# Ordering of the second-layer state-space scan on the Vector engine, which shares one buffer between its input product and its states, beside the gated MLP pipeline

A Trainium2 kernel in raw Bass, reviewed for correctness before it was run.

## The reference

~~~python
import numpy as np
import jax
import jax.numpy as jnp
def _softmax(x, axis=-1):
    return jax.nn.softmax(x, axis=axis)
def _gelu(x):
    return jax.nn.gelu(x, approximate=True)
def _silu(x):
    return jax.nn.silu(x)
def _sigmoid(x):
    return jax.nn.sigmoid(x)
def _layernorm(x, axis=-1, eps=1e-05):
    m = jnp.mean(x, axis=axis, keepdims=True)
    v = jnp.var(x, axis=axis, keepdims=True)
    return (x - m) / jnp.sqrt(v + eps)
def _scatter_add(tgt, idx, src, axis=0):
    return tgt.at[idx].add(src)
def _segment_sum(src, seg, n):
    return jax.ops.segment_sum(src, seg, n)
kernel_name = 'mk_prb_d2_jaxref_r8_d37282'
def setup_inputs(seed: int=0):
    np.random.seed(seed)
    _w = jnp.asarray
    def _L0_attn_setup():
        import jax, jax.numpy as jnp
        import numpy as np
        TOPK = 32
        NEG = -1e+30
        def hadamard(x):
            d = x.shape[-1]
            shape = x.shape
            x = x.reshape(-1, d)
            h = 1
            while h < d:
                x = x.reshape(-1, d // (2 * h), 2, h)
                a, b = (x[:, :, 0, :], x[:, :, 1, :])
                x = jnp.stack([a + b, a - b], axis=2).reshape(-1, d)
                h *= 2
            return (x * d ** (-0.5)).reshape(shape)
        key = jax.random.key(seed)
        ks = jax.random.split(key, 8)
        D, S, B = (256, 256, 1)
        Hi, Di, H, hd = (16, 128, 16, 128)
        w = 0.02
        return {'x': jax.random.normal(ks[0], (B, S, D), jnp.float32), 'wq_idx': jax.random.normal(ks[1], (D, Hi * Di), jnp.float32) * w, 'wk_idx': jax.random.normal(ks[2], (D, Di), jnp.float32) * w, 'w_iw': jax.random.normal(ks[3], (D, Hi), jnp.float32) * w, 'wq': jax.random.normal(ks[4], (D, H * hd), jnp.float32) * w, 'wk': jax.random.normal(ks[5], (D, hd), jnp.float32) * w, 'wv': jax.random.normal(ks[6], (D, hd), jnp.float32) * w, 'wo': jax.random.normal(ks[7], (H * hd, D), jnp.float32) * w}
    _L0_attn_in = _L0_attn_setup()
    def _L0_ffn_setup():
        import jax, jax.numpy as jnp
        import numpy as np
        B, S, D, H, E, TOP_K = (4, 256, 256, 512, 8, 2)
        key = jax.random.key(seed)
        k0, k1, k2, k3, k4 = jax.random.split(key, 5)
        scale = 0.02
        return {'hidden_states': jax.random.normal(k0, (B, S, D), jnp.float32), 'w_router': jax.random.normal(k1, (D, E), jnp.float32) * scale, 'w_gate': jax.random.normal(k2, (E, D, H), jnp.float32) * scale, 'w_up': jax.random.normal(k3, (E, D, H), jnp.float32) * scale, 'w_down': jax.random.normal(k4, (E, H, D), jnp.float32) * scale}
    _L0_ffn_in = _L0_ffn_setup()
    def _L1_attn_setup():
        import jax, jax.numpy as jnp
        import numpy as np
        import math
        D_MODEL = 128
        D_STATE = 16
        D_INNER = 256
        DT_RANK = 64
        DT_MIN, DT_MAX = (0.001, 0.1)
        BATCH, SEQ_LEN = (4, 512)
        key = jax.random.key(seed)
        k_x, k_wx, k_wdt, k_dt = jax.random.split(key, 4)
        x = jax.random.normal(k_x, (BATCH, SEQ_LEN, D_INNER), dtype=jnp.float32)
        A_log = jnp.log(jnp.tile(jnp.arange(1, D_STATE + 1, dtype=jnp.float32), (D_INNER, 1)))
        D_skip = jnp.ones((D_INNER,), dtype=jnp.float32)
        W_x = jax.random.normal(k_wx, (D_INNER, DT_RANK + 2 * D_STATE), dtype=jnp.float32) / math.sqrt(D_INNER)
        W_dt = jax.random.normal(k_wdt, (DT_RANK, D_INNER), dtype=jnp.float32) / math.sqrt(DT_RANK)
        dt_init = jnp.exp(jax.random.uniform(k_dt, (D_INNER,), dtype=jnp.float32) * (math.log(DT_MAX) - math.log(DT_MIN)) + math.log(DT_MIN))
        b_dt = dt_init + jnp.log(-jnp.expm1(-dt_init))
        return {'x': x, 'A_log': A_log, 'D_skip': D_skip, 'W_x': W_x, 'W_dt': W_dt, 'b_dt': b_dt}
    _L1_attn_in = _L1_attn_setup()
    def _L1_ffn_setup():
        import jax, jax.numpy as jnp
        import numpy as np
        def _sparsify_2to4(h):
            B, S, I = h.shape
            g = h.reshape(B, S, I // 4, 4)
            a = jnp.abs(g)
            _, idx = jax.lax.top_k(a, 2)
            pos = jnp.arange(4)
            mask = (pos == idx[..., 0:1]) | (pos == idx[..., 1:2])
            return (g * mask.astype(g.dtype)).reshape(B, S, I)
        key = jax.random.key(seed)
        k1, k2, k3, k4 = jax.random.split(key, 4)
        B, S, H, I = (4, 256, 256, 1024)
        x = jax.random.normal(k1, (B, S, H), dtype=jnp.float32)
        w_gate = jax.random.normal(k2, (H, I), dtype=jnp.float32) / np.sqrt(H)
        w_up = jax.random.normal(k3, (H, I), dtype=jnp.float32) / np.sqrt(H)
        w_down = jax.random.normal(k4, (I, H), dtype=jnp.float32) / np.sqrt(I)
        return {'x': x, 'w_gate': w_gate, 'w_up': w_up, 'w_down': w_down}
    _L1_ffn_in = _L1_ffn_setup()
    _d = {'L0_attn_x': _L0_attn_in['x'], 'L0_attn_wq_idx': _L0_attn_in['wq_idx'], 'L0_attn_wk_idx': _L0_attn_in['wk_idx'], 'L0_attn_w_iw': _L0_attn_in['w_iw'], 'L0_attn_wq': _L0_attn_in['wq'], 'L0_attn_wk': _L0_attn_in['wk'], 'L0_attn_wv': _L0_attn_in['wv'], 'L0_attn_wo': _L0_attn_in['wo'], 'L0_ffn_w_router': _L0_ffn_in['w_router'], 'L0_ffn_w_gate': _L0_ffn_in['w_gate'], 'L0_ffn_w_up': _L0_ffn_in['w_up'], 'L0_ffn_w_down': _L0_ffn_in['w_down'], 'L1_attn_A_log': _L1_attn_in['A_log'], 'L1_attn_D_skip': _L1_attn_in['D_skip'], 'L1_attn_W_x': _L1_attn_in['W_x'], 'L1_attn_W_dt': _L1_attn_in['W_dt'], 'L1_attn_b_dt': _L1_attn_in['b_dt'], 'L1_ffn_w_gate': _L1_ffn_in['w_gate'], 'L1_ffn_w_up': _L1_ffn_in['w_up'], 'L1_ffn_w_down': _L1_ffn_in['w_down']}
    _x0 = _d['L0_attn_x']
    _d['L0_attn_x'] = jax.random.normal(jax.random.fold_in(jax.random.key(seed), 1), (2, 512, 256), dtype=_x0.dtype)
    del _x0
    return _d
def reference(L0_attn_x, L0_attn_wq_idx, L0_attn_wk_idx, L0_attn_w_iw, L0_attn_wq, L0_attn_wk, L0_attn_wv, L0_attn_wo, L0_ffn_w_router, L0_ffn_w_gate, L0_ffn_w_up, L0_ffn_w_down, L1_attn_A_log, L1_attn_D_skip, L1_attn_W_x, L1_attn_W_dt, L1_attn_b_dt, L1_ffn_w_gate, L1_ffn_w_up, L1_ffn_w_down):
    def _L0_attn_ref(x, wq_idx, wk_idx, w_iw, wq, wk, wv, wo):
        import jax, jax.numpy as jnp
        import numpy as np
        TOPK = 32
        NEG = -1e+30
        def hadamard(x):
            d = x.shape[-1]
            shape = x.shape
            x = x.reshape(-1, d)
            h = 1
            while h < d:
                x = x.reshape(-1, d // (2 * h), 2, h)
                a, b = (x[:, :, 0, :], x[:, :, 1, :])
                x = jnp.stack([a + b, a - b], axis=2).reshape(-1, d)
                h *= 2
            return (x * d ** (-0.5)).reshape(shape)
        B, S, D = x.shape
        Di = wk_idx.shape[-1]
        Hi = w_iw.shape[-1]
        hd = wk.shape[-1]
        H = wq.shape[-1] // hd
        qi = hadamard((x @ wq_idx).reshape(B, S, Hi, Di))
        ki = hadamard(x @ wk_idx)
        iw = x @ w_iw
        logits = jax.nn.relu(jnp.einsum('bthd,bsd->bhts', qi, ki))
        I = jnp.einsum('bth,bhts->bts', iw, logits)
        t = jnp.arange(S)
        causal = t[None, :, None] >= t[None, None, :]
        I = jnp.where(causal, I, NEG)
        vals, idx = jax.lax.top_k(I, TOPK)
        valid = vals > NEG / 2
        q = (x @ wq).reshape(B, S, H, hd)
        k = x @ wk
        v = x @ wv
        gather = jax.vmap(lambda kk, ii: kk[ii])
        k_sel, v_sel = (gather(k, idx), gather(v, idx))
        scores = jnp.einsum('bthd,btkd->bhtk', q, k_sel) * hd ** (-0.5)
        scores = jnp.where(valid[:, None], scores, NEG)
        p = jax.nn.softmax(scores, axis=-1)
        o = jnp.einsum('bhtk,btkd->bthd', p, v_sel)
        return o.reshape(B, S, H * hd) @ wo
    def _L0_ffn_ref(hidden_states, w_router, w_gate, w_up, w_down):
        import jax, jax.numpy as jnp
        import numpy as np
        B, S, D, H, E, TOP_K = (4, 256, 256, 512, 8, 2)
        x = hidden_states.reshape(-1, hidden_states.shape[-1])
        T = x.shape[0]
        logits = x @ w_router
        probs = jax.nn.softmax(logits.astype(jnp.float32), axis=-1)
        rw, sel = jax.lax.top_k(probs, TOP_K)
        rw = rw / jnp.sum(rw, axis=-1, keepdims=True)
        rw = rw.astype(x.dtype)
        combine = jnp.zeros((T, E), x.dtype).at[jnp.arange(T)[:, None], sel].set(rw)
        out = jnp.zeros_like(x)
        for e in range(E):
            g = jax.nn.silu(x @ w_gate[e]) * (x @ w_up[e])
            y = g @ w_down[e]
            out = out + combine[:, e:e + 1] * y
        return out.reshape(hidden_states.shape)
    def _L1_attn_ref(x, A_log, D_skip, W_x, W_dt, b_dt):
        import jax, jax.numpy as jnp
        import numpy as np
        import math
        D_MODEL = 128
        D_STATE = 16
        D_INNER = 256
        DT_RANK = 64
        DT_MIN, DT_MAX = (0.001, 0.1)
        BATCH, SEQ_LEN = (4, 512)
        N = D_STATE
        xp = jnp.einsum('bld,de->ble', x, W_x)
        dt_low = xp[..., :DT_RANK]
        B_proj = xp[..., DT_RANK:DT_RANK + N]
        C_proj = xp[..., DT_RANK + N:]
        dt = jax.nn.softplus(jnp.einsum('blr,rd->bld', dt_low, W_dt) + b_dt)
        A = -jnp.exp(A_log)
        def step(h, inp):
            dt_t, Bp_t, C_t, x_t = inp
            dA = jnp.exp(dt_t[..., None] * A)
            h = dA * h + (dt_t * x_t)[..., None] * Bp_t[:, None, :]
            y = jnp.einsum('bdn,bn->bd', h, C_t)
            return (h, y)
        h0 = jnp.zeros((x.shape[0], D_INNER, N), dtype=x.dtype)
        xs = (jnp.swapaxes(dt, 0, 1), jnp.swapaxes(B_proj, 0, 1), jnp.swapaxes(C_proj, 0, 1), jnp.swapaxes(x, 0, 1))
        _, ys = jax.lax.scan(step, h0, xs)
        y = jnp.swapaxes(ys, 0, 1) + x * D_skip
        return y
    def _L1_ffn_ref(x, w_gate, w_up, w_down):
        import jax, jax.numpy as jnp
        import numpy as np
        def _sparsify_2to4(h):
            B, S, I = h.shape
            g = h.reshape(B, S, I // 4, 4)
            a = jnp.abs(g)
            _, idx = jax.lax.top_k(a, 2)
            pos = jnp.arange(4)
            mask = (pos == idx[..., 0:1]) | (pos == idx[..., 1:2])
            return (g * mask.astype(g.dtype)).reshape(B, S, I)
        h = jax.nn.silu(jnp.einsum('bsh,hi->bsi', x, w_gate)) * jnp.einsum('bsh,hi->bsi', x, w_up)
        h_sparse = _sparsify_2to4(h)
        return jnp.einsum('bsi,ih->bsh', h_sparse, w_down)
    x = L0_attn_x
    xn = _layernorm(x, axis=-1)
    x = x + _L0_attn_ref(xn, L0_attn_wq_idx, L0_attn_wk_idx, L0_attn_w_iw, L0_attn_wq, L0_attn_wk, L0_attn_wv, L0_attn_wo) + _L0_ffn_ref(xn, L0_ffn_w_router, L0_ffn_w_gate, L0_ffn_w_up, L0_ffn_w_down)
    xn = _layernorm(x, axis=-1)
    x = x + _L1_attn_ref(xn, L1_attn_A_log, L1_attn_D_skip, L1_attn_W_x, L1_attn_W_dt, L1_attn_b_dt) + _L1_ffn_ref(xn, L1_ffn_w_gate, L1_ffn_w_up, L1_ffn_w_down)
    return x
_drawn_inputs = setup_inputs
def setup_inputs(seed=0):
    import zlib
    import numpy as np
    out = dict(_drawn_inputs(seed))
    spreads = {'L1_attn_D_skip': (1.0, 0.2)}
    factors = {'L0_attn_wq': 6.885,
     'L0_attn_wk': 6.742,
     'L0_ffn_w_router': 3.038,
     'L0_ffn_w_gate': 2.711,
     'L0_ffn_w_up': 2.687,
     'L0_ffn_w_down': 2.686}
    for name, (base, spread) in spreads.items():
        noise = np.random.default_rng([zlib.crc32(name.encode()), seed]).standard_normal(out[name].shape)
        drawn = base * np.exp(spread * noise) if base else spread * noise
        out[name] = jnp.asarray(drawn.astype(out[name].dtype))
    for name, factor in factors.items():
        out[name] = (out[name] * factor).astype(out[name].dtype)
    return out
~~~

## The kernel before

This version failed with a data race:

~~~text
RaceCondition: Single-core race (core 0)
WRITE(dbx) without proper synchronization with prior op READ(dbx) which is DVE instruction #1166, but this WRITE is only synchronized with DVE instructions through #1165.
Prior Instruction I-5762 : DVE TensorTensor wait:S[z_y_add]>=R[DVE_tmp_5749] out=[dt.float32@hc_set:[[4096, 128], [1, 2048]]] in=[dt.float32@dbx_set:[[2048, 128], [1, 2048]], dt.float32@index_set+1024:[[4096, 128], [0, 2], [1, 1024]]] op=AluOpType.mult  update:S[z_hc]++1
Current Instruction I-5775 : DVE TensorTensor wait:S[z_bc1]>=R[DVE_tmp_5743] out=[dt.float32@dbx_set:[[2048, 128], [1, 2048]]] in=[dt.float32@xdt_set:[[2048, 128], [1, 2048]], dt.float32@index_set+2048:[[4096, 128], [0, 2], [1, 1024]]] op=AluOpType.mult  update:S[z_dbx]++1
~~~

Parts that the change does not touch are left out, as marked.

~~~python
from contextlib import ExitStack
import concourse.bass as bass
from concourse import mybir
F32 = mybir.dt.float32
F32R = mybir.dt.float32r
BF16 = mybir.dt.bfloat16
U32 = mybir.dt.uint32
I32 = mybir.dt.int32
ALU = mybir.AluOpType
ACT = mybir.ActivationFunctionType
AX = mybir.AxisListType
P = 128
NEG = -1e30
TAKEN = -3e38
EPS = 1e-5
def pipeline(eng, n, unroll, front, back):
    front(0, 0)
    with eng.Fori(0, n // unroll - 1) as i:
        for r in range(unroll):
            front(i * unroll + (r + 1), (r + 1) % unroll)
            back(i * unroll + r, r)
    base = n - unroll
# ... lines 23 to 32 left out
def two_layers(nc, x, wq_idx, wk_idx, w_iw, wq, wk, wv, wo, w_router, e_weights,
               a_log, d_skip, w_x, w_dt, b_dt, f_weights, out):
    NB, S, D = x.shape
    KD = D // P
    TOK = NB * S
    NT = TOK // P
    TB = S // P
    DI = wk_idx.shape[1]
    HI = w_iw.shape[1]
    HD = wk.shape[1]
    H = wq.shape[1] // HD
    SCALE = float(HD) ** -0.5
    NE, _, WE = e_weights.shape
    HE = WE // (3 * KD)
    HC = HE // P
    PICKS = 2
    BLOCKS = PICKS * TOK // P + NE
    assert (PICKS * TOK + NE * (P - 1)) // P <= BLOCKS
    NS = a_log.shape[1]
    R = w_dt.shape[0]
    FI = f_weights.shape[1] // (3 * KD)
    FC = FI // P
    TOPK = 32
# ... lines 56 to 58 left out
    slots_dram = nc.dram_tensor("slots_scratch", [BLOCKS * P, D], F32).ap()
    y_dram = nc.dram_tensor("y_scratch", [BLOCKS * P, D], F32).ap()
    bc_dram = nc.dram_tensor("bc_scratch", [2, NS, TOK], F32).ap()
    with ExitStack() as top:
        def sem(name):
            return top.enter_context(nc.semaphore(name))
        def sb_in(ctx):
            def sb(name, shape, dt=F32):
                return ctx.enter_context(nc.sbuf_tensor(name, shape, dt))
            return sb
        sb = sb_in(top)
        ps = top.enter_context(nc.psum_tensor("ps", [P, 8, 512], F32))
# ... lines 71 to 120 left out
        EW_PARTS = 4
# ... lines 122 to 127 left out
        NV = HD + HI + NE
        with ExitStack() as c:
# ... lines 130 to 192 left out
            NCONST = NE + 3 + NT + BLOCKS
# ... lines 194 to 376 left out
        with ExitStack() as c:
# ... lines 378 to 383 left out
            NR = 4
# ... lines 385 to 504 left out
        with ExitStack() as c:
# ... lines 506 to 528 left out
            ROUNDS = TOPK // 8
            G0, U0, DN0 = 0, KD * HE, 2 * KD * HE
            UN = 6
            TI = NT * UN // BLOCKS
# ... lines 533 to 682 left out
        with ExitStack() as c:
# ... lines 684 to 702 left out
            FP = 3 * KD * FI // (NB * H // 2)
# ... lines 704 to 953 left out
        CH = KD
# ... lines 955 to 1058 left out
                    act.wait_ge(s_abs, NB * CH)
                    act.activation(soft[:, :, :], soft[:, :, :], ACT.Exp, scale=-1.0).then_inc(s_soft, 1)
                    act.wait_ge(s_soft, 1)
                    act.activation(soft[:, :, :], soft[:, :, :], ACT.Ln, bias=1.0).then_inc(s_soft, 1)
                    act.activation(a_neg[:, :, :], a_neg[:, :, :], ACT.Exp).then_inc(s_a, 1)
                @block.vector
                def _(dve):
                    layernorm_vector(dve, None, s_stat, s_std, s_rstd, s_xn)
                    for g in range(NT // 2):
                        dve.wait_ge(xt_hi, 2 * g + 2)
                        dve.tensor_tensor(pair(xnT_l, g), pair(xf, g), pair(xnT_h, g).bitcast(F32),
                                          ALU.subtract).then_inc(xt_lo, 1)
                    for b in range(NB):
                        dve.wait_ge(dl_hi, b + 1)
                        dve.wait_ge(s_bc, b + 1)
                        dve.tensor_tensor(dl_l[:, b * S:(b + 1) * S], ps[0:R, 4 + b, :],
                                          dl_h[:, b * S:(b + 1) * S].bitcast(F32),
                                          ALU.subtract).then_inc(dl_lo, 1)
                    dve.wait_ge(al_in, 48)
                    for k in range(CH):
                        dve.tensor_scalar(yT[:, k, :], xf[:, k, :], ds_[:, k:k + 1], None,
                                          ALU.mult).then_inc(s_fin, 1)
                    for n in range(NB * CH):
                        b, k = n // CH, n % CH
                        dve.wait_ge(s_abs, n + 1)
                        dve.tensor_scalar(dt[:, k, b * S:(b + 1) * S], ps[:, n, :], bd[:, k:k + 1], 0.0,
                                          ALU.add, ALU.max).then_inc(s_relu, 1)
                    dve.wait_ge(s_a, 1)
                    dve.tensor_scalar(a_neg[:, :, :], a_neg[:, :, :], -1.0, None, ALU.mult).then_inc(s_fin, 1)
                    dve.wait_ge(s_relu, NB * CH)
                    dve.wait_ge(s_soft, 2)
                    dve.tensor_tensor(dt[:, :, :], dt[:, :, :], soft[:, :, :], ALU.add).then_inc(s_dt, 1)
                    dve.wait_ge(s_dt, 1)
                    dve.tensor_tensor(xdt[:, :, :], dt[:, :, :], xf[:, :, :], ALU.mult).then_inc(s_fin, 1)
        with ExitStack() as c:
            s = sb_in(c)
            bcast = index[:, :, :].rearrange("p (u g a) s -> p u g (a s)", u=2, g=2)
            da = s("da", [P, 2, CH, NB, S])
            dbx = s("dbx", [P, CH, TOK])
            hst = dbx
            hc = s("hc", [P, 2, CH, TOK])
            xcur_h = s("xcur_h", [P, KD, P], F32R)
            xcur_l = s("xcur_l", [P, KD, P], F32R)
            wg_h, wg_l, wu_h, wu_l = (
                w[:, at * KD * FI:(at + 1) * KD * FI].rearrange("p (k n) -> p k n", k=KD)
                for at in range(2) for w in (fw_h, fw_l))
            wd_h, wd_l = (w[:, 2 * KD * FI:].rearrange("p (c n) -> p c n", c=FC) for w in (fw_h, fw_l))
            sil = s("sil", [P, 2, 512])
            hid = s("f_hid", [P, FI])
            mag = xn[:, NT // 2:, :].rearrange("p j d -> p (j d)")
            hT = xn[:, 0:NT // 2, :].rearrange("p j (c t) -> p (j c) t", t=P)
            cmp = s("f_cmp", [P, 6, FI // 4], BF16)
            win = s("f_win", [P, 8, FI // 4], BF16)
            hT_h = s("f_hT_h", [P, FC, P], F32R)
            hT_l = s("f_hT_l", [P, FC, P], F32R)
            bc_in = [sem("z_bc0"), sem("z_bc1")]
            da_zero = sem("z_da_zero")
            x_cur = sem("z_x_cur")
            acc_add = sem("z_acc_add")
            da_ready = sem("z_da")
            s_dbx = sem("z_dbx")
            s_scan = sem("z_scan")
            hc_ready = sem("z_hc")
            y_add = sem("z_y_add")
            gu_ps = sem("z_gu_ps")
            s_silu = sem("z_silu")
            s_prod = sem("z_prod")
            s_abs = sem("z_abs")
            s_cmp = sem("z_cmp")
            s_sparse = sem("z_sparse")
            ht_ps = sem("z_ht_ps")
            ht_cp = sem("z_ht_cp")
            ht_hi = sem("z_ht_hi")
            ht_lo = sem("z_ht_lo")
            dn_ps = sem("z_dn_ps")
            yt_ps = sem("z_yt_ps")
            s_out = sem("z_out")
            out_done = sem("z_out_done")
            bc_v = bc_dram.rearrange("g n t -> n g t")
            with nc.Block() as block:
                @block.sync
                def _(sp):
                    with sp.Fori(0, NS // 2) as i:
                        for u in range(2):
                            sp.wait_ge(hc_ready, 2 * i + (u + 1))
                            sp.dma_start(bcast[:, u, :, :], bc_v[bass.ds(2 * i + u, 1), :, :]
                                         .broadcast_to([P, 2, TOK])).then_inc(bc_in[u], 16)
                    for b in range(NB):
                        sp.wait_ge(s_out, TB // 2 * (b + 1))
                        sp.dma_start(out_rows[:, b * TB:(b + 1) * TB, :],
                                     acc[:, b * TB:(b + 1) * TB, :]).then_inc(out_done, 16)
                    sp.wait_ge(out_done, 16 * NB)
                @block.gpsimd
                def _(pool):
                    pool.sem_inc(y_add, 2)
                    pool.sem_inc(ht_lo, 1)
                    for u in range(2):
                        for k in range(CH):
                            pool.memset(da[:, u, k, :, 0:1], 0.0).then_inc(da_zero, 1)
                    with pool.Fori(0, NT) as i:
                        pool.wait_ge(ht_cp, 2 * i + 4)
                        pool.wait_ge(dn_ps, i + 1)
                        pool.sem_inc(stand, 1)
                        split_hi(pool, hT_h[:, :, :], hT[:, :, :]).then_inc(ht_hi, 1)
                        pool.wait_ge(ht_hi, i + 1)
                        pool.tensor_tensor(hT_l[:, :, :], hT[:, :, :], hT_h[:, :, :].bitcast(F32),
                                           ALU.subtract).then_inc(ht_lo, 1)
                        for u in range(2):
                            pool.wait_ge(hc_ready, 2 * i + (u + 3))
                            pool.wait_ge(y_add, 2 * i + (u + 2))
                            pool.tensor_tensor(yT[:, :, :], yT[:, :, :], hc[:, u, :, :],
                                               ALU.add).then_inc(y_add, 1)
                @block.tensor
                def _(pe):
                    pe.sem_inc(dn_ps, 1)
                    def hidden(i, r):
                        pe.wait_ge(x_cur, 2 * i + 2)
                        for m in range(2):
                            pe.wait_ge(s_prod, 2 * i + (m + 1))
                            for bank, wh, wl in ((2 * m, wg_h, wg_l), (2 * m + 1, wu_h, wu_l)):
                                for k in range(KD):
                                    last = matmul3(pe, ps[:, bank, :], xcur_h[:, k, :], xcur_l[:, k, :],
                                                   wh[:, k, m * 512:(m + 1) * 512],
                                                   wl[:, k, m * 512:(m + 1) * 512], k == 0, k == KD - 1)
                            last.then_inc(gu_ps, 1)
                    def down(i, r):
                        pe.wait_ge(s_sparse, 4 * i + 4)
                        pe.wait_ge(ht_cp, 2 * i + 2)
                        for m in range(2):
                            for n in range(4):
                                q = 4 * m + n
                                last = pe.transpose(ps[:, 4 + m, n * P:(n + 1) * P],
                                                    hid[:, q * P:(q + 1) * P], ident[:, :])
                            last.then_inc(ht_ps, 1)
                        pe.wait_ge(ht_lo, i + 2)
                        pe.wait_ge(acc_add, i + 1)
                        for n in range(FC):
                            last = matmul3(pe, ps[:, 6, 0:D], hT_h[:, n, :], hT_l[:, n, :], wd_h[:, n, :],
                                           wd_l[:, n, :], n == 0, n == FC - 1)
                        last.then_inc(dn_ps, 1)
                    pipeline(pe, NT, 1, hidden, down)
                    pe.wait_ge(y_add, NS + 2)
                    for g in range(NT // 2):
                        for m in range(2):
                            for k in range(CH):
                                last = pe.transpose(ps[:, g, (2 * m + k) * P:(2 * m + k + 1) * P],
                                                    yT[:, k, (2 * g + m) * P:(2 * g + m + 1) * P], ident[:, :])
                        last.then_inc(yt_ps, 1)
                @block.scalar
                def _(act):
                    act.sem_inc(ht_cp, 2)
                    def decay(i, u):
                        act.wait_ge(s_scan, 2 * i + (u + 1))
                        for k in range(CH):
                            act.activation(da[:, u, k, :, 1:S],
                                           dt[:, k, :].rearrange("p (b t) -> p b t", b=NB)[:, :, 1:S],
                                           ACT.Exp, scale=a_neg[:, k, bass.ds(2 * i + u, 1)])\
                                .then_inc(da_ready, 1)
                    def silu(i):
                        act.wait_ge(gu_ps, 2 * i + 1)
                        for m in range(2):
                            act.wait_ge(gu_ps, 2 * i + (m + 1))
                            act.activation(sil[:, m, :], ps[:, 2 * m, :], ACT.Silu).then_inc(s_silu, 1)
                    def fetch(i):
                        for src, dst in ((xnT_h, xcur_h), (xnT_l, xcur_l)):
                            act.activation(dst[:, :, :], src[:, :, bass.ds(i * P, P)], ACT.Copy)\
                                .then_inc(x_cur, 1)
                    def magnitude(i):
                        act.wait_ge(s_prod, 2 * i + 4)
                        act.activation(mag, hid[:, :], ACT.Abs).then_inc(s_abs, 1)
                    def turned(i):
                        act.wait_ge(ht_lo, i + 1)
                        for m in range(2):
                            act.wait_ge(ht_ps, 2 * i + (m + 1))
                            act.activation(hT[:, 4 * m:4 * m + 4, :],
                                           ps[:, 4 + m, :].rearrange("p (c t) -> p c t", t=P),
                                           ACT.Copy).then_inc(ht_cp, 1)
                    act.wait_ge(da_zero, 4)
                    fetch(0)
                    silu(0)
                    magnitude(0)
                    decay(0, 0)
                    decay(0, 1)
                    with act.Fori(0, NT - 1) as i:
                        act.wait_ge(gu_ps, 2 * i + 2)
                        fetch(i + 1)
                        turned(i)
                        silu(i + 1)
                        decay(i + 1, 0)
                        magnitude(i + 1)
                        decay(i + 1, 1)
                    turned(NT - 1)
                @block.vector
                def _(dve):
                    dve.sem_inc(s_scan, 2)
                    dve.sem_inc(hc_ready, 2)
                    dve.sem_inc(s_prod, 2)
                    dve.sem_inc(acc_add, 1)
                    def state(i, u):
                        dve.wait_ge(bc_in[u], 16 * (i + 1))
                        b_all = bcast[:, u, 0:1, :].broadcast_to([P, CH, TOK])
                        c_all = bcast[:, u, 1:2, :].broadcast_to([P, CH, TOK])
                        dve.tensor_tensor(dbx[:, :, :], xdt[:, :, :], b_all, ALU.mult).then_inc(s_dbx, 1)
                        dve.wait_ge(s_dbx, 2 * i + (u + 1))
                        dve.wait_ge(da_ready, 4 * i + (2 * u + 2))
                        dve.tensor_tensor_scan(hst[:, :, :].rearrange("p k t -> p (k t)"),
                                               da[:, u, :, :, :].rearrange("p k b t -> p (k b t)"),
                                               dbx[:, :, :].rearrange("p k t -> p (k t)"), 0.0,
                                               ALU.mult, ALU.add).then_inc(s_scan, 1)
                        dve.wait_ge(s_scan, 2 * i + (u + 3))
                        dve.wait_ge(y_add, 2 * i + (u + 1))
                        dve.tensor_tensor(hc[:, u, :, :], hst[:, :, :], c_all, ALU.mult).then_inc(hc_ready, 1)
                    def product(i):
                        dve.wait_ge(ht_ps, 2 * i)
                        product_first(i)
                    def product_first(i):
                        for m in range(2):
                            dve.wait_ge(s_silu, 2 * i + (m + 1))
                            dve.tensor_tensor(hid[:, m * 512:(m + 1) * 512], sil[:, m, :], ps[:, 2 * m + 1, :],
                                              ALU.mult).then_inc(s_prod, 1)
                    def sparsify(i):
                        h4 = hid[:, :].rearrange("p (g f) -> p f g", f=4)
                        a4 = mag.rearrange("p (g f) -> p f g", f=4)
                        G = FI // 4
                        dve.wait_ge(s_abs, i + 1)
                        for at, first, n in ((0, 0, 3), (3, 1, 2), (5, 2, 1)):
                            dve.tensor_tensor(cmp[:, at:at + n, :],
                                              a4[:, first:first + 1, :].broadcast_to([P, n, G]),
                                              a4[:, first + 1:4, :], ALU.is_ge).then_inc(s_cmp, 1)
                        c01, c02, c03, c12, c13, c23 = (cmp[:, n, :] for n in range(6))
                        dve.wait_ge(s_cmp, 10 * i + 3)
                        dve.tensor_tensor(win[:, 0, :], c01, c02, ALU.add).then_inc(s_cmp, 1)
                        dve.tensor_tensor(win[:, 1:3, :], cmp[:, 3:5, :], cmp[:, 4:6, :], ALU.add)\
                            .then_inc(s_cmp, 1)
                        dve.tensor_tensor(win[:, 3, :], c02, c12, ALU.add).then_inc(s_cmp, 1)
                        dve.wait_ge(s_cmp, 10 * i + 6)
                        dve.tensor_tensor(win[:, 5, :], win[:, 1, :], c01, ALU.subtract).then_inc(s_cmp, 1)
                        dve.tensor_tensor(win[:, 4, :], win[:, 0, :], c03, ALU.add).then_inc(s_cmp, 1)
                        dve.tensor_tensor(win[:, 7, :], win[:, 2, :], c03, ALU.add).then_inc(s_cmp, 1)
                        dve.tensor_tensor(win[:, 6, :], c23, win[:, 3, :], ALU.subtract).then_inc(s_cmp, 1)
                        dve.wait_ge(s_cmp, 10 * i + 10)
                        for f, bound, op in ((0, 2.0, ALU.is_ge), (1, 1.0, ALU.is_ge), (3, 1.0, ALU.is_le),
                                             (2, 0.0, ALU.is_ge)):
                            dve.scalar_tensor_tensor(h4[:, f, :], win[:, 4 + f, :], bound, h4[:, f, :],
                                                     op, ALU.mult).then_inc(s_sparse, 1)
                    def residual(i):
                        dve.wait_ge(dn_ps, i + 2)
                        row = acc[:, bass.ds(i, 1), :].rearrange("p a d -> p (a d)")
                        dve.tensor_tensor(row, ps[:, 6, 0:D], row, ALU.add).then_inc(acc_add, 1)
                    product_first(0)
                    sparsify(0)
                    with dve.Fori(0, NT - 1) as i:
                        state(i, 0)
                        product(i + 1)
                        state(i, 1)
                        sparsify(i + 1)
                        residual(i)
                    state(NT - 1, 0)
                    state(NT - 1, 1)
                    residual(NT - 1)
                    dve.wait_ge(acc_add, NT + 1)
                    for g in range(NT // 2):
                        dve.wait_ge(yt_ps, g + 1)
                        rows = acc[:, 2 * g:2 * g + 2, :].rearrange("p j d -> p (j d)")
                        dve.tensor_tensor(rows, ps[:, g, :], rows, ALU.add).then_inc(s_out, 1)
_INS = ['L0_attn_x', 'L0_attn_wq_idx', 'L0_attn_wk_idx', 'L0_attn_w_iw', 'L0_attn_wq', 'L0_attn_wk',
        'L0_attn_wv', 'L0_attn_wo', 'L0_ffn_w_router', 'L0_experts',
        'L1_attn_A_log', 'L1_attn_D_skip', 'L1_attn_W_x', 'L1_attn_W_dt', 'L1_attn_b_dt', 'L1_mlp']
def kernel(**inputs):
    import numpy as _np
    import concourse.bacc as _bacc
    from concourse import mybir as _mybir
    from concourse.bass_utils import run_bass_kernel_spmd as _run
    def by_partition(w):
        w = w.reshape(*w.shape[:-2], -1, P, w.shape[-1])
        w = _np.moveaxis(w, -3, -2)
        return w.reshape(*w.shape[:-2], -1)
    given = dict(inputs)
    for name, layer in (('L0_experts', 'L0_ffn'), ('L1_mlp', 'L1_ffn')):
        given[name] = _np.concatenate([by_partition(_np.asarray(inputs[f'{layer}_{w}']))
                                       for w in ('w_gate', 'w_up', 'w_down')], axis=-1)
    nc = _bacc.Bacc("TRN2", target_bir_lowering=False, num_devices=1)
    arrays, args = {}, []
    for name in _INS:
        a = given[name]
        if a.ndim == 1:
            a = a.reshape(-1, P).T
        a = _np.ascontiguousarray(a)
        arrays[f"in_{name}"] = a
        args.append(nc.dram_tensor(f"in_{name}", a.shape, _mybir.dt.from_np(a.dtype), kind="ExternalInput").ap())
    shape = inputs['L0_attn_x'].shape
    args.append(nc.dram_tensor("out", shape, _mybir.dt.float32, kind="ExternalOutput").ap())
    two_layers(nc, *args)
    r = _run(nc, [arrays], core_ids=[0])
    return r.results[0]["out"]
~~~

## The change

The last block runs the selective scan of layer two, two states per trip, interleaved with the 2:4 sparse MLP, one 128-token tile per trip. `dbx` holds the scan's input product and then, in place, its states, which saves a full-width buffer. Before a new product is written into `dbx`, the Vector engine now waits on `hc_ready` until the previous state's multiplication by C has finished reading it. The initial credit of two on `hc_ready` lets the first state start at once.

~~~diff
--- before.py
+++ after.py
@@ -1255,8 +1255,9 @@
                     dve.sem_inc(s_prod, 2)
                     dve.sem_inc(acc_add, 1)
                     def state(i, u):
                         dve.wait_ge(bc_in[u], 16 * (i + 1))
+                        dve.wait_ge(hc_ready, 2 * i + (u + 2))
                         b_all = bcast[:, u, 0:1, :].broadcast_to([P, CH, TOK])
                         c_all = bcast[:, u, 1:2, :].broadcast_to([P, CH, TOK])
                         dve.tensor_tensor(dbx[:, :, :], xdt[:, :, :], b_all, ALU.mult).then_inc(s_dbx, 1)
                         dve.wait_ge(s_dbx, 2 * i + (u + 1))
~~~

## The check

The check is the build for the chip, then a run in the instruction-level simulator with its race detector on. The run must end, and the outputs must be finite and agree with the reference within bounds. The ways it can end:

A. it passes
B. a data race: two accesses to the same memory (SBUF, PSUM or DRAM) that nothing orders, a PSUM bank conflict among them
C. a semaphore race: a wait that different increments can meet, or an increment or clear that is not ordered with a wait and can change what the wait sees
D. deadlock or hang: instructions wait on each other for ever, whether the build finds the cycle, the simulator stops, or the run times out
E. NaN or inf turns up in an output or on the way
F. wrong values: finite, but they differ from the reference by more than the check allows
G. a read of memory that was never written or still holds another tile's data, or an access out of bounds
H. the build refuses the kernel: no space, an operand or instruction that the hardware rules do not allow, or a check of the builder such as low-precision accumulation
I. the chip stops the program with an error

## The review, before the run

**`dbx`/`hst`, the reported race.** Three Vector instructions touch it per state: the product, the in-place scan and the C product. Program order alone is no protection. The Trainium skill (VectorE: DVE Perf Modes) says the drain between Vector instructions does not make data visible, and the race detector agreed.
- The new line is `dve.wait_ge(hc_ready, 2 * i + (u + 2))`. After `dve.sem_inc(hc_ready, 2)` and 2i+u earlier states, the value is exactly 2i+u+2.
- state(0,0) waits for 2, the credit. state(0,1) waits for 3, which only state(0,0)'s C product can supply. state(7,1) waits for 17.
- Only the Vector engine increments `hc_ready`, and each awaited increment comes from an earlier instruction of its own queue. The wait adds no cycle.
- Product to scan is held by `s_dbx` ≥ 2i+u+1. Scan to C product is held by `s_scan` ≥ 2i+u+3, with a credit of 2. Both are exact.

**Other scan buffers.**
- `hc[u]`: the write waits for `y_add` ≥ 2i+u+1, the value after the add of state(i-1,u). The pool waits for `hc_ready` ≥ 2i+u+3, and for its own previous add. Safe.
- `bcast[u]`: the load of trip i waits for `hc_ready` ≥ 2i+u+1, which is state(i-1,u) finished. Each `bc_in[u]` has one DMA in flight. Safe.
- `da[u]`: decay waits for `s_scan` ≥ 2i+u+1. The scan waits for `da_ready` ≥ 4i+2u+2, two increments per decay. The zero columns reach the scan through `da_zero` ≥ 4. Safe.

**MLP buffers, next in line if a second race was hidden by the first.**
- `hid`: product(i+1) waits for `ht_ps` ≥ 2i+2. That implies down(i)'s transposes, hence `s_sparse` ≥ 4i+4 and, through `s_abs`, magnitude(i). The same chain protects `mag`, and `win[4:8]` against the next sparsify.
- `cmp`: three, three and four increments match waits at 10i+3, 10i+6 and 10i+10.
- Banks 0–3: hidden waits for `s_prod` ≥ 2i+m+1, with a credit of 2, so product(i-1,m) and the silu before it are done. `sil` follows through `gu_ps`.
- Banks 4 and 5: `ht_cp` ≥ 2i+2. Bank 6: `acc_add` ≥ i+1 and `dn_ps` ≥ i+2.
- `xcur`: fetch(i+1) waits for `gu_ps` ≥ 2i+2. `hT`: `ht_lo` ≥ i+1. `hT_h` and `hT_l`: `dn_ps` ≥ i+1 before the write, `ht_lo` ≥ i+2 before the read. Safe.

**Tail.** PE reuses banks 0–3 after `y_add` ≥ 18, which is 2+16. down(7) had already waited on sparsify(7), so every product and silu is done. `acc_add` ≥ 9 orders the residual rows. `s_out` at 2 and 4 matches the two stores.

**Deadlock.** The first two trips were followed over all engines.
- state(0,1) needs state(0,0), whose `y_add` ≥ 1 is met by credit.
- product(1) needs down(0)'s transposes and silu(1). Neither waits on state(0,1).
- magnitude(1) follows decay(1,0), which needs only scan(0,0).
- state(1,0) needs the pool's first add, which needs turned(0) and `hc_ready` ≥ 3.
- Pool and SP trip counts agree: NT = NS/2 = 8.

**Layout and numerics.** `da` flattens as (k b t) and `dbx` as (k t) with t = b·S + t, so they line up, and the zero column resets each batch. The scan reads and writes the same element, so in-place use is sound. The four sparsity tests reproduce top-2 with ties going to the lower index.

**Build.** One more wait of a form used throughout; no new semaphore or memory.

**Least trust.** The code after the second state had not been reached under the detector, so the tail and the final values rest on reading alone. The omitted earlier blocks did run without a report up to this point.

Chances: A 0.87, B 0.05, C 0.01, D 0.01, E 0.01, F 0.03, G 0.01, H 0.01, I 0.00.
Forecast: A

## The result

The version passed the check.

## Why

**The reported pair.** The earlier run named a read of `dbx` by the C product and the next write of `dbx` by an input product. The operand offsets place them. `index_set+1024` is the C half of slot 0, and `index_set+2048` is the B half of slot 1. The pair is therefore `state(i, 0)` followed by `state(i, 1)`. The report prints no trip number.

**Why the old waits did not cover it.** Before its first write, `state(i, 1)` waited only for `dve.wait_ge(bc_in[u], 16 * (i + 1))`. That load waits for `hc_ready` at 2i+2, which is `state(i-1, 1)` finished, one state too early. Inside the loop, only `product(i + 1)` stands between the two states, and it waits on `ht_ps` and `s_silu`. Neither follows from the C product. The last Vector completion waited for was the scan, through `dve.wait_ge(s_scan, 2 * i + (u + 3))`. This fits the report's "only synchronized with DVE instructions through #1165", with the read at #1166.

**Why the new wait does.** `dve.wait_ge(hc_ready, 2 * i + (u + 2))` sits ahead of the write to `dbx`. The credit is 2, and 2i+u states precede this one, so the awaited value is the previous state's increment exactly, or the credit itself for the first state. The last state, i=7 and u=1, waits for 17.
- With `u + 1` it would have asked only for the state before the previous one, and the reported pair would have stayed unordered.
- With `u + 3` the state would have waited for its own C product, which stands later in the same queue, and the run would have hung.
- Without `dve.sem_inc(hc_ready, 2)`, which stands earlier in the Vector code, the first state would have hung before reaching the new line: the load behind `bc_in[0]` waits for `hc_ready` at 1, and nothing would have supplied it.

These variants were not run.

**The rest of the scan.** `hc[u]` is rewritten after `dve.wait_ge(y_add, 2 * i + (u + 1))`, the count that the add of `state(i-1, u)` brings. The pool reads `hc[u]` after `pool.wait_ge(hc_ready, 2 * i + (u + 3))`. `da[u]` is rewritten after `act.wait_ge(s_scan, 2 * i + (u + 1))`, which is the scan of `state(i-1, u)`.

**The new wait and progress.** Only the Vector engine raises `hc_ready`, and the awaited increment belongs to an earlier instruction of its queue. That C product needs `y_add`, which the pool supplies from states already done or from its credit of 2. The added wait therefore asks for nothing from code behind it.

**The interleaved MLP.** `product(i + 1)` overwrites `hid` after `dve.wait_ge(ht_ps, 2 * i)` called with i+1, so after both groups of four transposes of `down(i)`. In `sparsify`, three, three and four increments meet the waits at 10i+3, 10i+6 and 10i+10. PE takes banks 0 to 3 for the final transposes after `pe.wait_ge(y_add, NS + 2)`, which is 18 with NS=16. By then `down` of the last trip has waited for `s_sparse`, so the products and silus have finished with those banks.

**What the evidence decides.** The two runs differ by one line. The earlier one stopped at this pair; the later one ended, raised no race and matched the reference. That settles the fix for these inputs and this build. It does not show whether the wait is needed at u=0 inside the loop: `sparsify(i + 1)` already waits there for Vector increments issued after the C product of `state(i, 1)`. At u=0 it may be redundant. It also does not give the numerical margin.

## On a chip

The Trainium skill (ScalarE: Activation LUTs) describes Exp, Ln and Silu as table approximations that are not exact in fp32; near-ties in the 2:4 selection could then fall the other way from the reference. No chip run is shown, so both the result and the cost of the added wait on hardware stay open.

## The review in hindsight

The review was right. The deciding step was counting the new wait against real values: "After `dve.sem_inc(hc_ready, 2)` and 2i+u earlier states, the value is exactly 2i+u+2". It paired that with the progress check that "each awaited increment comes from an earlier instruction of its own queue". Together they close both the race and the hang that a wrong constant would have caused. It then went on to the tail and the MLP buffers, where a second race could have been hidden behind the first.

Two details are loose. It backed the need for the wait with the skill page's passage on the drain, but what that page measures is a read after a write. The reported pair is a write after a read, and there the tool message alone is the evidence.

It also wrote that "The code after the second state had not been reached under the detector". The report's offsets show slot 0 followed by slot 1, but no trip is printed or counted out, so this was an inference stated as fact. Neither point touches the forecast.

## What to carry to other kernels

When one buffer holds both a product and the states computed in place from it, the last read of one round must be covered by a wait or an explicit drain before the first write of the next, even when both run on the same engine; the failing run shows the detector asks for such an order. A wait on a double-buffered load may vouch only for the same slot of the previous trip, so work out which instruction it really follows. For a wait on an engine's own counter, compute credit plus earlier increments: here one less would have left the reported pair unordered, and one more would have waited on the state's own C product.
